# A change to a kernel

A Trainium2 kernel in raw Bass. Each change is traced through the code before it is run; then its result is given, and at the end why.

## The inputs

From the reference program:

~~~python
kernel_name = 'mk_decoder_postln_d1_seqx_r8_d9b96c'
~~~

The reference program's inputs, by name, type and shape:

~~~text
x: float32 [1, 1024, 128]
ctx_1024: float32 [1, 6404, 128]
L0_attn_U: float32 [128, 32]
L0_xattn_Wq: float32 [128, 128]
L0_xattn_bq: float32 [128]
L0_xattn_Wk: float32 [128, 128]
L0_xattn_bk: float32 [128]
L0_xattn_Wv: float32 [128, 128]
L0_xattn_bv: float32 [128]
L0_xattn_Wo: float32 [128, 128]
L0_xattn_bo: float32 [128]
L0_ffn_clip_x: float32 [1]
L0_ffn_clip_down: float32 [1]
L0_ffn_w_gate: float32 [352, 128]
L0_ffn_w_up: float32 [352, 128]
L0_ffn_w_down: float32 [128, 352]
~~~

## The kernel

This version passes the check below. Parts that the changes do not touch are left out, as marked.

~~~python
import math
from contextlib import ExitStack
import concourse.bass as bass
from concourse import mybir
F32 = mybir.dt.float32
BF16 = mybir.dt.bfloat16
I32 = mybir.dt.int32
ALU = mybir.AluOpType
ACT = mybir.ActivationFunctionType
AX = mybir.AxisListType
P = 128
D = 128
R = 32
T = 1024
TQ = T // P
HQ = 512
S = 6404
NT = -(-S // P)
LAST = S - (NT - 1) * P
CT = 3
NC = NT // CT
CK = CT * P
H = 16
DH = D // H
G = 4
NG = H // G
R2 = 2
G2 = G // R2
KR = 59
W2 = P // R2
K_LOAD = 16 * 3 * R2
Q_LOAD = 16 * 4 * R2
BU = 3
KS = 4
BPC = CT * G // BU
NP = 8
VPC = 4
AHEAD = 5
V_AHEAD = 2 * VPC
DVE_ROWS = 5
PHASES = NG * (T // HQ)
LAST_UNITS = (CT - 1) * G + 1
LAST_BPC = LAST_UNITS // BU
BPP = (NC - 1) * BPC + LAST_BPC
BLOCKS = PHASES * BPP
I = 352
IT = -(-I // P)
ISPANS = [(P, 0, 2), (I - 2 * P, 2, 3)]
EPS = 1e-5
QMAX = 127.0
ROUND = 1.5 * 2.0 ** 23
SCORE_LIMIT = 60.0
SCALE = float(DH) ** -0.5
LOG2E = math.log2(math.e)
QSCALE = SCALE * LOG2E
EW = 512
EH = EW // 2
E_BLOCK = BPC - 2
E_UNITS = NC - 2
# ... lines 60 to 62 left out
E_MIN = -116.0
E_STEPS = 12
E_TAKEN = 4
assert NT == NC * CT and 2 * BPC == NP and NC % KS == 1 and NG % KS == 0 and LAST <= P // G
assert LAST_UNITS % BU == 0 and LAST_BPC == 3 and BLOCKS % NP == 0
def decoder_layer(nc, x, ctx_in, U, Wq, bq, Wk, bk, Wv, bv, Wo, bo, clip_x, clip_down,
                  w_gate, w_up, w_down, out, score_limit=SCORE_LIMIT):
    stack = ExitStack()
    with stack:
        def sb(name, shape, dt=F32):
            return stack.enter_context(nc.sbuf_tensor(name, shape, dt))
        def sem(name):
            return stack.enter_context(nc.semaphore(name))
        k_parts_dram = nc.dram_tensor("k_parts_dram", [NC, 3, P, CK], BF16, kind="Internal")
        q_parts_dram = nc.dram_tensor("q_parts_dram", [2, 3, P, HQ], BF16, kind="Internal")
        shift_dram = nc.dram_tensor("shift_dram", [2, NG, 3, G, HQ], BF16, kind="Internal")
        ps = stack.enter_context(nc.psum_tensor("ps", [P, 8, 512], F32))
        ACC = [6, 7]
# ... lines 81 to 118 left out
        ctx_nat = sb("ctx_nat", [P, 4, CT, D])
        ctx_t = sb("ctx_t", [P, 2, CK])
        kf = sb("kf", [P, 2, CK])
        bias_rows = sb("bias_rows", [2, D])
        bias_turned = sb("bias_turned", [2, D])
        k_parts = sb("k_parts", [P, 4, 3, CK], BF16)
        q_parts = sb("q_parts", [P, 2, 3, HQ], BF16)
        qf = sb("qf", [P, 2, HQ])
# ... lines 127 to 132 left out
        v_all = sb("v_all", [P, NT, H, DH + 1])
        k_op = sb("k_op", [P, KS, G2, CK], BF16)
        q_op = sb("q_op", [P, 2, G2, HQ], BF16)
        v_op = sb("v_op", [P, 2, CT, G * (DH + 1)])
# ... lines 137 to 164 left out
        gmax = sb("gmax", [P, 8])
        gmax_row = sb("gmax_row", [1, 2])
        act_s = sb("act_s", [P, 8])
        gu_s = sb("gu_s", [P, 2, IT])
        xq_t = sb("xq_t", [P, T], BF16)
        probs_flat = probs.rearrange("p n u t -> p (n u t)")
        attn_e = probs_flat[:, (NP * BU * 512 - TQ * T):].rearrange("p (j t) -> p j t", j=TQ)
        kr = probs[:, 0].rearrange("p u t -> p (u t)").rearrange("p (k t) -> p k t", k=4)
        hq = k_parts.rearrange("p a b c -> p (a b c)")[:, 0:IT * T].rearrange("p (i t) -> p i t", i=IT)
        silu = attn_e[:, 0:IT, :]
        h_f = attn_e[:, IT:2 * IT, :]
        x2_t = attn_e[:, 2 * IT, :]
        x_loaded, u_loaded, w_loaded, ffn_w_loaded = (
            sem("x_loaded"), sem("u_loaded"), sem("w_loaded"), sem("ffn_w_loaded"))
        ctx_loaded = [sem(f"ctx_loaded{i}") for i in range(4)]
        w_turned, wo_loaded, x1_bo_ready = sem("w_turned"), sem("wo_loaded"), sem("x1_bo_ready")
        consts_ready, pe_consts_ready = sem("consts_ready"), sem("pe_consts_ready")
        dve_step, act_step, pool_step = sem("dve_step"), sem("act_step"), sem("pool_step")
        pe_setup, dve_setup, act_setup = sem("pe_setup"), sem("dve_setup"), sem("act_setup")
        dist_done, attn_e_ready, attn_o_done = sem("dist_done"), sem("attn_e_ready"), sem("attn_o_done")
        ctx_turned, ctx_t_ready = sem("ctx_turned"), sem("ctx_t_ready")
        k_projected, v_projected = sem("k_projected"), sem("v_projected")
        kf_ready, k_hi_ready, k_r_ready, k_mid_ready = (
            sem("kf_ready"), sem("k_hi_ready"), sem("k_r_ready"), sem("k_mid_ready"))
        k_parts_ready, v_ready, k_abs_ready = sem("k_parts_ready"), sem("v_ready"), sem("k_abs_ready")
        k_parts_written = [sem(f"k_parts_written{i}") for i in range(4)]
        q_parts_ready, q_parts_written = sem("q_parts_ready"), sem("q_parts_written")
        zero_shift_written, shift_written = sem("zero_shift_written"), sem("shift_written")
        flag_ready = sem("flag_ready")
        k_loaded = [sem(f"k_loaded{i}") for i in range(KS)]
        q_loaded = [sem("q_loaded0"), sem("q_loaded1")]
        v_staged = sem("v_staged")
        scores_done, probs_ready, values_done = sem("scores_done"), sem("probs_ready"), sem("values_done")
        acc_step, e_step, e_probs = sem("acc_step"), sem("e_step"), sem("e_probs")
        e_pow_ready = sem("e_pow_ready")
        att_ready, o_written = sem("att_ready"), sem("o_written")
        g_k_loaded, g_q_loaded = sem("g_k_loaded"), sem("g_q_loaded")
        g_scores_done, g_max_taken = sem("g_scores_done"), sem("g_max_taken")
        g_turned, g_shift_step = sem("g_turned"), sem("g_shift_step")
        pe_tail, dve_tail, act_tail = sem("pe_tail"), sem("dve_tail"), sem("act_tail")
        out_written = sem("out_written")
        class Chain:
            def __init__(self, engine, semaphore):
                self.engine, self.semaphore, self.count = engine, semaphore, 0
            def step(self, instruction):
                self.count += 1
                instruction.then_inc(self.semaphore, 1)
                self.engine.wait_ge(self.semaphore, self.count)
        x_rows = x.rearrange("a (p j) d -> (a p) j d", j=TQ)
        out_rows = out.rearrange("a (p j) d -> (a p) j d", j=TQ)
        ctx_flat = ctx_in.rearrange("a s d -> (a s) d")
        ctx_rows = ctx_flat[0:(NT - 1) * P, :].rearrange("(p j) d -> p j d", j=NT - 1)
        def row_bc(ap):
            v = ap.rearrange("(a n) -> a n", a=1)
            return bass.AP(v.tensor, v.offset, [[0, P], [1, ap.shape[0]]])
        def e_count(ph, c):
            return ph * E_UNITS + max(c - 1, 0) + 1
        def e_low(ap):
            return ap.bitcast(mybir.dt.int16).rearrange("p (t w) -> p t w", w=2)[:, :, 0]
        block = stack.enter_context(nc.Block())
        def load_k(sp, slot, chunk, group, signal, counter=None, count=None):
            src = k_parts_dram[chunk, 0, group, :]
            rows = P // (NG * R2)
            starts = [sp.snap(src.offset + r * (rows * CK)) for r in range(R2)]
            if counter is not None:
                sp.wait_ge(counter, count)
            for r in range(R2):
                for a, b, parts in ((0, 24, 3), (24, 40, 2), (40, 56, 2)):
                    sp.dma_start(k_op[W2 * r + a:W2 * r + b, slot, :, :].rearrange("p i t -> p (i t)"),
                                 bass.AP(src.tensor, starts[r],
                                         [[P * CK, parts], [G2 * CK, DH], [1, G2 * CK]])
                                 ).then_inc(signal, 16)
        def load_q(sp, slot, half, group_rows, group, signal, counter=None, count=None):
            src = q_parts_dram[half, 0, group_rows, :]
            rows = P // (NG * R2)
            starts = [[sp.snap(src.offset + n * (P * HQ) + r * (rows * HQ)) for r in range(R2)]
                      for n in range(3)]
            if counter is not None:
                sp.wait_ge(counter, count)
            for r in range(R2):
                for n, (a, b, copies) in enumerate(((0, 24, 3), (24, 40, 2), (40, 56, 2))):
                    sp.dma_start(q_op[W2 * r + a:W2 * r + b, slot, :, :].rearrange("p i t -> p (i t)"),
                                 bass.AP(src.tensor, starts[n][r],
                                         [[0, copies], [G2 * HQ, DH], [1, G2 * HQ]])
                                 ).then_inc(signal, 16)
                sp.dma_start(q_op[W2 * r + 56:W2 * r + 59, slot, :, :].rearrange("p i t -> p (i t)"),
                             shift_dram[half, group, :, G2 * r:G2 * r + G2, :].rearrange("j i t -> j (i t)")
                             ).then_inc(signal, 16)
        def general_shift_sp(sp):
            with sp.Fori(0, 2) as half:
                with sp.Fori(0, NG) as g:
                    n = half * NG + g
                    load_q(sp, 0, half, bass.ds(g * 32, 32), g, g_q_loaded, g_turned, n + 1)
                    with sp.Fori(0, NC) as c:
                        load_k(sp, 1, c, bass.ds(g * 32, 32), g_k_loaded,
                               g_scores_done, n * (NC * G) + c * G + 1)
                    dst = shift_dram[half, g, 0, :, :]
                    offsets = [sp.snap(dst.offset + j * (G * HQ)) for j in range(3)]
                    sp.wait_ge(g_shift_step, 5 * n + 5)
                    for j in range(3):
                        sp.dma_start(bass.AP(dst.tensor, offsets[j], [[P, 4], [HQ, G], [1, P]]),
                                     shift_parts[:, j, :]).then_inc(shift_written, 16)
        def general_shift_dve(dve):
            with dve.Fori(0, 2 * NG) as n:
                dve.memset(row_max[:], -3.0e38).then_inc(g_max_taken, 1)
                with dve.Fori(0, NC) as c:
                    for k in range(G):
                        dve.wait_ge(g_scores_done, n * (NC * G) + c * G + (k + 2))
                        dve.wait_ge(g_max_taken, n * (2 * NC * G + 1) + c * (2 * G) + (2 * k + 1))
                        dve.tensor_reduce(chunk_max[:, :, k], ps[:, 0:4, 0:CK], AX.X, ALU.max
                                          ).then_inc(g_max_taken, 1)
                        dve.wait_ge(g_max_taken, n * (2 * NC * G + 1) + c * (2 * G) + (2 * k + 2))
                        dve.tensor_tensor(row_max[:, :, k], row_max[:, :, k], chunk_max[:, :, k],
                                          ALU.max).then_inc(g_max_taken, 1)
                dve.wait_ge(g_turned, n + 2)
                dve.tensor_scalar(shift_f[:, 0, :], ps[0:16, 4, 0:P], -1.0, None, ALU.mult
                                  ).then_inc(g_shift_step, 1)
                dve.wait_ge(g_shift_step, 5 * n + 1)
# ... lines 283 to 292 left out
        def general_shift_pe(pe):
            pe.sem_inc(g_scores_done, 1)
            pe.sem_inc(g_turned, 1)
            with pe.Fori(0, 2 * NG) as n:
                with pe.Fori(0, NC) as c:
                    pe.wait_ge(g_q_loaded, n * Q_LOAD + Q_LOAD)
                    pe.wait_ge(g_k_loaded, n * (K_LOAD * NC) + c * K_LOAD + K_LOAD)
                    for k in range(G):
                        a, i = W2 * (k // G2), k % G2
                        pe.wait_ge(g_max_taken, n * (2 * NC * G + 1) + c * (2 * G) + (2 * k + 1))
                        for j in range(4):
                            last = pe.matmul(ps[:, j, 0:CK], q_op[a:a + KR, 0, i, P * j:P * j + P],
                                             k_op[a:a + KR, 1, i, :], start=True, stop=True)
                        last.then_inc(g_scores_done, 1)
# ... lines 307 to 310 left out
        def _(sp):
            sp.dma_start(x_nat[:], x_rows).then_inc(x_loaded, 16)
            def load_ctx(c0, k):
                sp.dma_start(ctx_nat[:, k % 4], ctx_rows[:, bass.ds((c0 + k) * CT, CT), :]
                             ).then_inc(ctx_loaded[k % 4], 16)
            def store_k(c0, k):
                sp.wait_ge(k_parts_ready, c0 + (k + 1))
                sp.dma_start(k_parts_dram[c0 + k].rearrange("a p t -> p a t"), k_parts[:, k % 4]
                             ).then_inc(k_parts_written[k % 4], 16)
            for k in range(4):
                load_ctx(0, k)
# ... lines 322 to 337 left out
            sp.dma_start(shift_dram[:].rearrange("a g j k t -> (a g) (j k t)"),
                         bass.AP(zeros_bf[0:8, :].tensor, zeros_bf[0:8, :].offset,
                                 [list(zeros_bf[0:8, :].ap[0]), [0, 3 * G], [1, HQ]])
                         ).then_inc(zero_shift_written, 16)
            sp.wait_ge(k_parts_written[0], 16)
            load_k(sp, 0, 0, slice(0, 32), k_loaded[0])
            with sp.Fori(2, NC // 4) as r:
                c0 = r * 4
                for k in range(4):
                    sp.wait_ge(ctx_turned, c0 + (k - 3))
                    load_ctx(c0, k)
                    store_k(c0 - 8, k + 2)
            last = NC - 1
            sp.wait_ge(ctx_turned, last - 3)
            sp.dma_start(ctx_nat[:, 0, 0:CT - 1], ctx_rows[:, last * CT:last * CT + CT - 1, :]
                         ).then_inc(ctx_loaded[0], 16)
            tail = ctx_flat[S - P // G:S, :]
            sp.dma_start(ctx_nat[:, 0, CT - 1],
                         bass.AP(tail.tensor, tail.offset, [[0, G]] + [list(v) for v in tail.ap])
                         ).then_inc(ctx_loaded[0], 16)
            store_k(NC - 9, 2)
            for half in range(2):
                sp.wait_ge(q_parts_ready, half + 1)
                sp.dma_start(q_parts_dram[half].rearrange("a p t -> p a t"), q_parts[:, half]
                             ).then_inc(q_parts_written, 16)
            for c in range(NC - 6, NC - 4):
                store_k(c - c % 4, c % 4)
            sp.wait_ge(zero_shift_written, 16)
            sp.wait_ge(q_parts_written, 32)
            load_q(sp, 0, 0, slice(0, 32), 0, q_loaded[0])
            sp.wait_ge(scores_done, AHEAD)
            for c in range(1, KS):
                load_k(sp, c, c, slice(0, 32), k_loaded[c], k_parts_written[c], 16)
            for c in range(NC - 4, NC):
                store_k(c - c % 4, c % 4)
            def all_written():
                for slot in range(4):
                    sp.wait_ge(k_parts_written[slot], 16 * len(range(slot, NC, 4)))
            sp.wait_ge(flag_ready, 1)
            with sp.If(sp.value_load(flag[0:1, 0:1]) > 0):
                all_written()
                sp.wait_ge(k_loaded[1], K_LOAD)
                general_shift_sp(sp)
                sp.wait_ge(shift_written, 48 * 2 * NG)
                load_q(sp, 0, 0, slice(0, 32), 0, g_q_loaded, g_turned, 2 * NG + 1)
                load_k(sp, 1, 1, slice(0, 32), g_k_loaded, g_scores_done, 2 * NG * NC * G + 1)
            all_written()
            for ph in range(PHASES):
                half, g = divmod(ph, NG)
                f0 = ph * BPP
                def load(slot, before, chunk, group):
                    load_k(sp, slot, chunk, slice(32 * group, 32 * group + 32), k_loaded[slot],
                           scores_done, before + AHEAD)
                with sp.Fori(0, NC // KS - 1) as r:
                    for k in range(KS):
                        load((ph + k) % KS, f0 + r * (KS * BPC) + (k + 1) * BPC, r * KS + (k + KS), g)
                load(ph % KS, f0 + (NC - KS) * BPC, NC - 1, g)
                if ph < PHASES - 1:
                    after = (g + 1) % NG
                    load_q(sp, 1 - ph % 2, (ph + 1) // NG, slice(32 * after, 32 * after + 32), after,
                           q_loaded[1 - ph % 2])
                    for k in range(KS):
                        done = BPP if k == KS - 1 else (NC - KS + k + 1) * BPC
                        load((ph + 1 + k) % KS, f0 + done, k, after)
                if ph:
                    half, g = divmod(ph - 1, NG)
                    sp.wait_ge(att_ready, ph)
                    for k in range(G):
                        sp.dma_start(o_t[32 * g + DH * k:32 * g + DH * k + DH, HQ * half:HQ * half + HQ],
                                     att_rows[32 * k:32 * k + DH, :]).then_inc(o_written, 16)
            sp.wait_ge(dve_tail, TAIL_OUT)
            sp.dma_start(out_rows[:, 0:DVE_ROWS, :], res[:, 0:DVE_ROWS, :]).then_inc(out_written, 16)
            sp.wait_ge(out_written, 32)
        @block.gpsimd
        def _(pool):
            chain = Chain(pool, pool_step)
            chain.step(pool.memset(ident[:], 0.0))
            chain.step(pool.affine_select(out=ident[:], in_=ident[:], compare_op=ALU.not_equal,
                                          fill=1.0, base=0, pattern=[[-1, P]], channel_multiplier=1))
            pool.memset(n_sel[:], 0.0)
            pool.memset(two[:], 2.0)
            pool.memset(y_rhs[:], 0.0)
            chain.step(pool.memset(last_rows[:], 1.0))
# ... lines 421 to 426 left out
            for w, turned in ((wk_sb, wk_turned), (wq_sb, wq_turned), (bias_rows, bias_turned)):
                pool.wait_ge(w_loaded, W_LOADS)
                for r in range(R2):
                    pool.tensor_copy(
                        turned[:].rearrange("p (g r d i) -> p g r d i", g=NG, r=R2, i=G2)[:, :, r],
                        w[:].rearrange("p (g i r d) -> p g r d i", g=NG, r=R2, i=G2)[:, :, r]
                        ).then_inc(w_turned, 1)
            def third_part(c0, k):
                pool.wait_ge(k_mid_ready, c0 + (k + 1))
                pool.tensor_tensor(k_parts[:, k % 4, 2, :], kr[:, k % 4, :], k_parts[:, k % 4, 1, :],
                                   ALU.subtract).then_inc(k_parts_ready, 1)
# ... lines 438 to 444 left out
                                          channel_multiplier=-1))
            pool.memset(zeros_bf[:], 0.0)
            pool.memset(v_all[:, :, :, DH:DH + 1], 1.0)
            chain.step(pool.memset(k_op[:], 1.0))
            pool.tensor_copy(ident_bf[:], ident[:])
            pool.memset(q_op[:], 0.0).then_inc(consts_ready, 1)
            pool.memset(ones_row[:], 1.0)
            pool.memset(ones_sq[:], 1.0).then_inc(probs_ready, 2)
            for k in range(4):
                third_part(4, k)
            with pool.Fori(2, NC // 4) as r:
                for k in range(4):
                    third_part(r * 4, k)
            third_part(NC - 1, 0)
            pool.wait_ge(wo_loaded, 32)
            pool.wait_ge(dve_setup, V_X1)
            pool.tensor_tensor(
                x1_bo[:], x1[:],
                bass.AP(bo_bc[:].tensor, bo_bc[:].offset, [list(bo_bc[:].ap[0]), [0, TQ], [1, D]]),
                ALU.add).then_inc(x1_bo_ready, 1)
            def stage(slot, m, tile, head):
                pool.wait_ge(v_ready, NC + 1)
                pool.wait_ge(values_done, m * VPC + VPC)
                pool.tensor_copy(
                    v_op[:, slot].rearrange("p j (h d) -> p j h d", h=G),
                    v_all[:, bass.ds(tile, CT), head:head + G, :]).then_inc(v_staged, 1)
            def powers(ph, c):
                pool.wait_ge(e_step, E_STEPS * (e_count(ph, c) - 1) + 2)
                pool.tensor_scalar(e_pow[:], e_low(e_t[:]), float(2 ** 23), float(EXP2_LEAD),
                                   ALU.mult, ALU.add).then_inc(e_pow_ready, 1)
            for ph in range(PHASES):
                for c in range(NC):
                    m = ph * NC + c
                    stage(m % 2, m, c * CT, ph % NG * G)
                    if c != 1 and c < NC - 1:
                        powers(ph, c)
        @block.scalar
        def _(act):
            chain = Chain(act, act_step)
            act.dma_start(u_sb[:], U).then_inc(u_loaded, 16)
            act.dma_start(wk_sb[:], Wk).then_inc(w_loaded, 16)
            act.dma_start(bias_rows[0:1, :], bk.rearrange("(a n) -> a n", a=1)).then_inc(w_loaded, 16)
            act.dma_start(bias_rows[1:2, :], bq.rearrange("(a n) -> a n", a=1)).then_inc(w_loaded, 16)
            act.dma_start(wv_sb[:], Wv).then_inc(w_loaded, 16)
            act.dma_start(bv_bc[:], row_bc(bv)).then_inc(w_loaded, 16)
            act.dma_start(wq_sb[:], Wq).then_inc(w_loaded, 16)
            act.wait_ge(dve_setup, V_Y)
            act.activation(y_sq[:], y_rhs[0:R, :], ACT.Square).then_inc(act_setup, 1)
            def turn_ctx(c0, k, first):
                act.wait_ge(ctx_turned, c0 + (k + 1))
                if not (first and k < 2):
                    act.wait_ge(v_projected, c0 + (k - 1))
                act.activation(ctx_t[:, k % 2, :], ps[:, k % 2, 0:CK], ACT.Copy).then_inc(ctx_t_ready, 1)
            def whole(c0, k, first):
                act.wait_ge(k_projected, c0 + (k + 1))
                if not (first and k < 2):
                    act.wait_ge(k_r_ready, c0 + (k - 1))
                act.activation(kf[:, k % 2, :], ps[:, 2 + k % 2, 0:CK], ACT.Identity,
                               bias=bias_cols[:, 0:1]).then_inc(kf_ready, 1)
            def first_part(c0, k, first):
                if not first:
                    act.wait_ge(k_parts_written[k % 4], c0 * 4 + 16 * (k // 4))
                act.wait_ge(kf_ready, c0 + (k + 1))
                act.activation(k_parts[:, k % 4, 0, :], kf[:, k % 2, :], ACT.Copy
                               ).then_inc(k_hi_ready, 1)
            def second_part(c0, k):
                act.wait_ge(k_r_ready, c0 + (k + 1))
                act.activation(k_parts[:, k % 4, 1, :], kr[:, k % 4, :], ACT.Copy
                               ).then_inc(k_mid_ready, 1)
            def prepare(c0, k, first, fresh):
                if not fresh or k >= 1:
                    if first and k == 1:
                        act.wait_ge(dve_setup, V_BIAS)
                    whole(c0, k - 1, first)
                turn_ctx(c0, k, first)
                if not fresh or k >= 1:
                    first_part(c0, k - 1, first)
                if not fresh or k >= 2:
                    second_part(c0, k - 2)
# ... lines 524 to 561 left out
            act.wait_ge(k_parts_ready, NC)
            def exponentials(b, count, columns=BU * 512):
                act.wait_ge(scores_done, count)
                bank = BU * (b % 2)
                act.activation(probs[:, b % NP].rearrange("p u t -> p (u t)")[:, 0:columns],
                               ps[:, bank:bank + BU, :].rearrange("p u t -> p (u t)")[:, 0:columns],
                               ACT.Exp, scale=1.0 / LOG2E).then_inc(probs_ready, 1)
            def shared(s):
                return BU * 512 - EW if s == E_BLOCK else BU * 512
            for ph in range(PHASES):
                f = ph * BPP
                for s in range(BPC):
                    exponentials(f + s, f + (s + 1 + AHEAD), shared(s))
                for s in range(BPC, 2 * BPC):
                    exponentials(f + s, f + (s + 1 + AHEAD))
                with act.Fori(0, E_UNITS // 2) as r:
                    for s in range(2 * BPC, 4 * BPC):
                        exponentials(f + s, r * (2 * BPC) + (f + s + 1 + AHEAD), shared(s % BPC))
                for s in range((NC - 1) * BPC, BPP):
                    exponentials(f + s, f + (s + 1 + AHEAD))
            act.wait_ge(pe_tail, TAIL_ATT_T)
            act.activation(o_t[32 * (NG - 1):P, HQ:T], ps[32 * (NG - 1):P, 1, :], ACT.Copy
                           ).then_inc(act_tail, 1)
            act.preload_act_table(ACT.Sqrt)
            def norm(signal, target):
                act.wait_ge(dve_tail, signal)
                for j in range(DVE_ROWS, TQ):
                    last = act.activation(target[:, j, :], res[:, j, :], ACT.Identity,
                                          scale=rstd[:, j:j + 1], bias=shift[:, j:j + 1])
                return last
# ... lines 592 to 615 left out
        def spread(dve, js):
            for j in js:
                last = dve.bn_stats(stats[:, j, :], res[:, j, :])
            return last
        def moments(dve):
            for j in range(TQ):
                last = dve.bn_aggr(mean_var[:, j, :], stats[:, j, :])
            return last
        def normalise(dve, target, js):
            for j in js:
                last = dve.tensor_scalar(target[:, j, :], res[:, j, :], mean_var[:, j, 0:1],
                                         rstd[:, j:j + 1], ALU.subtract, ALU.mult)
            return last
        @block.vector
        def _(dve):
# ... lines 631 to 637 left out
            dve.tensor_copy(bias_cols[:, 0:1], ps[:, 5, 0:1])
            dve.tensor_scalar(bias_cols[:, 1:2], ps[:, 5, 1:2], QSCALE, None, ALU.mult
                              ).then_inc(dve_setup, 1)
            dve.tensor_copy(y_lhs[0:R, :], ps[0:R, 6:8, :].rearrange("p b t -> p (b t)")
                            ).then_inc(dve_setup, 1)
            def split(c0, k, first, between=None):
                kk = k % 2
                dve.wait_ge(v_projected, c0 + (k + 1))
                dve.tensor_tensor(
                    v_all[:, bass.ds((c0 + k) * CT, CT), :, 0:DH],
                    ps[:, 4 + kk, 0:CK].rearrange("p (j h d) -> p j h d", j=CT, d=DH),
                    bass.AP(bv_bc[:].tensor, bv_bc[:].offset,
                            [list(bv_bc[:].ap[0]), [0, CT], [DH, H], [1, DH]]),
                    ALU.add).then_inc(v_ready, 1)
                dve.wait_ge(kf_ready, c0 + (k + 1))
                dve.tensor_reduce(k_abs[:, bass.ds(c0 + k, 1)], kf[:, kk, :], AX.X, ALU.max,
                                  apply_absolute_value=True).then_inc(k_abs_ready, 1)
                if between is not None:
                    between()
                dve.wait_ge(k_hi_ready, c0 + (k + 1))
# ... lines 658 to 670 left out
            def ffn_weights():
# ... lines 672 to 677 left out
                for rows, a, b in ISPANS:
                    dve.tensor_scalar(w_gu_scale[0:rows, :, a:b], w_gu_max[0:rows, :, a:b], 1.0 / QMAX,
                                      None, ALU.mult)
                chain.step(dve.tensor_scalar(w_dn_s[:, 1:2], w_dn_s[:, 0:1], 1.0 / QMAX, None, ALU.mult))
                for rows, a, b in ISPANS:
                    dve.reciprocal(w_gu_inv[0:rows, :, a:b], w_gu_scale[0:rows, :, a:b])
# ... lines 684 to 693 left out
                for w, _, q in each:
                    last = dve.tensor_scalar(q, w, ROUND, None, ALU.subtract)
                dve.tensor_scalar(dn_diag[:], ident[:], w_dn_s[:, 1:2], None, ALU.mult)
                chain.step(last)
            ffn_weights()
# ... lines 699 to 725 left out
            dve.wait_ge(act_setup, ACT_SIG)
            chain.step(dve.tensor_scalar(sig[:], sig[:], 1.0, None, ALU.add))
            chain.step(dve.reciprocal(sig[:], sig[:]))
            chain.step(dve.tensor_scalar(sig[:], sig[:], 1.0 / QMAX, None, ALU.mult))
            split(4, 3, False)
            with dve.Fori(2, NC // 4) as r:
                for k in range(4):
                    split(r * 4, k, False)
            def largest():
                dve.wait_ge(k_abs_ready, NC)
                dve.tensor_reduce(kq_max[:, 0:1], k_abs[:], AX.X, ALU.max)
                chain.step(dve.tensor_reduce(kq_max[:, 1:2], q_abs[:], AX.X, ALU.max))
                dve.tensor_tensor(kq_max[:, 2:3], kq_max[:, 0:1], kq_max[:, 1:2], ALU.mult
                                  ).then_inc(dve_setup, 1)
# ... lines 740 to 745 left out
            chain.step(dve.tensor_reduce(bound[:, H:H + 1], bound[:, 0:H], AX.X, ALU.max))
            dve.tensor_scalar(flag[:], bound[:, H:H + 1], score_limit * LOG2E, None, ALU.is_gt
                              ).then_inc(flag_ready, 1)
            dve.wait_ge(flag_ready, 1)
            with dve.If(dve.value_load(flag[0:1, 0:1]) > 0):
                general_shift_dve(dve)
            dve.tensor_tensor(v_all[:, NT - 1].rearrange("p (g k) d -> p g k d", k=G),
                              v_all[:, NT - 1].rearrange("p (g k) d -> p g k d", k=G),
                              bass.AP(last_rows[:].tensor, last_rows[:].offset,
                                      [list(last_rows[:].ap[0]), [0, NG], [1, G], [0, DH + 1]]),
                              ALU.mult).then_inc(v_ready, 1)
            def add_acc(ph):
                dve.wait_ge(values_done, V_AHEAD + VPC * NC * (ph + 1))
                acc_chain.step(dve.tensor_copy(acc_sb[:], ps[:, ACC[0], :]))
                acc_chain.step(dve.tensor_tensor(acc_sb[:], acc_sb[:], ps[:, ACC[1], :], ALU.add))
            acc_chain = Chain(dve, acc_step)
            halves = (slice(0, EH), slice(EH, EW))
            def take(ph, c):
                block = ph * BPP + c * BPC + E_BLOCK
                bank = BU * (block % 2) + BU - 1
                done = E_STEPS * (e_count(ph, c) - 1)
                dve.wait_ge(scores_done, block + 1 + AHEAD)
                for cols in halves:
                    score = ps[:, bank, 512 - EW + cols.start:512 - EW + cols.stop]
# ... lines 770 to 794 left out
            def turn_acc():
                acc_chain.step(dve.transpose(acc_t[:].rearrange("p n d -> p (n d)"), acc_sb[:]))
                acc_chain.step(dve.reciprocal(att_rden[:], acc_t[:, :, DH]))
                acc_chain.step(dve.tensor_tensor(
                    acc_t[:, :, 0:DH], acc_t[:, :, 0:DH],
                    bass.AP(att_rden[:].tensor, att_rden[:].offset,
                            [list(att_rden[:].ap[0]), [1, HQ // R], [0, DH]]), ALU.mult))
# ... lines 802 to 815 left out
            for b in range(2):
# ... lines 817 to 822 left out
                if b == 0:
                    add_acc(PHASES - 1)
                    dve.wait_ge(pe_tail, TAIL_ACC_T)
                    turned = ps[:, 0, :].rearrange("p (j k d) -> p j k d", j=4, k=G)
                    acc_chain.step(dve.reciprocal(last_rden[:], turned[:, :, :, DH]))
                    rden = last_rden[:].rearrange("p j k -> p (j k)")
                    dve.tensor_tensor(
                        last_att[:], turned[:, :, :, 0:DH],
                        bass.AP(rden.tensor, rden.offset, [list(rden.ap[0]), [G, 4], [1, G], [0, DH]]),
                        ALU.mult).then_inc(att_ready, 1)
                    dve.wait_ge(pe_tail, TAIL_DN_BC)
# ... lines 834 to 844 left out
            def norm(std, target):
                dve.wait_ge(act_tail, std)
                chain.step(dve.reciprocal(rstd[:], rstd[:]))
                dve.scalar_tensor_tensor(out=shift[:], in0=mean_var[:, :, 0], scalar=-1.0, in1=rstd[:],
                                         op0=ALU.mult, op1=ALU.mult).then_inc(dve_tail, 1)
                normalise(dve, target, range(DVE_ROWS)).then_inc(dve_tail, 1)
            norm(ACT_STD2, x2)
            dve.wait_ge(dve_tail, TAIL_X2)
            dve.wait_ge(act_tail, ACT_X2)
            def global_scale(column, signal):
                dve.wait_ge(pe_tail, signal)
                dve.tensor_reduce(gmax_row[:, column:column + 1], ps[0:1, 2, 0:P], AX.X, ALU.max
                                  ).then_inc(dve_tail, 1)
                dve.wait_ge(pe_tail, signal + 1)
                chain.step(dve.tensor_scalar(act_s[:, 2 * column:2 * column + 1], ps[:, 2, P:P + 1],
                                             sig[:, column:column + 1], None, ALU.mult))
                dve.reciprocal(act_s[:, 2 * column + 1:2 * column + 2],
                               act_s[:, 2 * column:2 * column + 1]).then_inc(dve_tail, 1)
# ... lines 863 to 869 left out
            for rows, a, b in ISPANS:
                dve.tensor_scalar(gu_s[0:rows, :, a:b], w_gu_scale[0:rows, :, a:b],
                                  act_s[0:rows, 0:1], None, ALU.mult)
            dve.wait_ge(act_tail, ACT_XR)
            chain.step(dve.tensor_scalar(xq_t[:, HQ:T], x2_t[:, HQ:T], ROUND, QMAX, ALU.subtract,
                                         ALU.min))
            dve.tensor_scalar(xq_t[:], xq_t[:], -QMAX - 1.0, None, ALU.max).then_inc(dve_tail, 1)
            for rows, a, b in ISPANS:
                for i in range(a, b):
# ... lines 879 to 894 left out
            for rows, i in ((P, 0), (P, 1), (I - 2 * P, 2)):
                if i:
                    dve.wait_ge(act_tail, ACT_HR + i - 1)
                chain.step(dve.tensor_scalar(hq[0:rows, i, :], h_f[0:rows, i, :], ROUND, QMAX,
                                             ALU.subtract, ALU.min))
                dve.tensor_scalar(hq[0:rows, i, :], hq[0:rows, i, :], -QMAX - 1.0, None, ALU.max
                                  ).then_inc(dve_tail, 1)
            for b in range(2):
                js = slice(4 * b, 4 * b + 4)
                dve.wait_ge(pe_tail, TAIL_DOWN + b)
                chain.step(dve.scalar_tensor_tensor(
                    out=res[:, js, :], in0=ps[:, b, :].rearrange("p (j d) -> p j d", j=4),
                    scalar=act_s[:, 2:3],
                    in1=bass.AP(dn_bc[:].tensor, dn_bc[:].offset, [list(dn_bc[:].ap[0]), [0, 4], [1, D]]),
                    op0=ALU.mult, op1=ALU.mult))
                chain.step(dve.tensor_tensor(res[:, js, :], res[:, js, :], x2[:, js, :], ALU.add))
# ... lines 911 to 915 left out
        def _(pe):
# ... lines 917 to 926 left out
            last.then_inc(pe_setup, 1)
            pe.wait_ge(w_turned, 3 * R2)
            pe.transpose(ps[:, 5, 0:2], bias_turned[:], ident[0:2, 0:2]).then_inc(pe_setup, 1)
            def turn(c0, k, first):
                pe.wait_ge(ctx_loaded[k % 4], c0 * 4 + 16)
                if not (first and k < 2):
                    pe.wait_ge(ctx_t_ready, c0 + (k - 1))
                for j in range(CT):
                    last = pe.transpose(ps[:, k % 2, P * j:P * j + P], ctx_nat[:, k % 4, j, :], ident[:])
                last.then_inc(ctx_turned, 1)
            def project(c0, k, first):
                pe.wait_ge(ctx_t_ready, c0 + (k + 1))
                if not (first and k < 2):
                    pe.wait_ge(kf_ready, c0 + (k - 1))
                    pe.wait_ge(v_ready, c0 + (k - 1))
                pe.matmul(ps[:, 2 + k % 2, 0:CK], wk_turned[:], ctx_t[:, k % 2, :],
                          start=True, stop=True).then_inc(k_projected, 1)
                for j in range(CT):
                    last = pe.matmul(ps[:, 4 + k % 2, P * j:P * j + P],
                                     ctx_t[:, k % 2, P * j:P * j + P], wv_sb[:], start=True, stop=True)
                last.then_inc(v_projected, 1)
            def prepare(c0, k):
                turn(c0, k, False)
                project(c0, k - 1, False)
# ... lines 951 to 969 left out
            def attend(j):
                pe.wait_ge(attn_e_ready, j + 1)
                for b in range(2):
                    last = pe.matmul(ps[:, 4 + b, :], x_nat[:, j, :], attn_e[:, j, HQ * b:HQ * b + HQ],
                                     start=(j == 0), stop=(j == TQ - 1), skip_group_check=True)
                if j == TQ - 1:
                    last.then_inc(attn_o_done, 1)
# ... lines 977 to 1014 left out
            pe.matmul(ps[:, ACC[1], :], ident_bf[:], k_op[:, 1].rearrange("p i t -> p (i t)")[:, 0:HQ],
                      start=True, stop=True).then_inc(scores_done, AHEAD)
            pe.wait_ge(ctx_loaded[0], 16 * (NC // 4) + 32)
            pe.wait_ge(ctx_t_ready, NC - 2)
# ... lines 1019 to 1026 left out
            with pe.If(pe.value_load(flag[0:1, 0:1]) > 0):
                general_shift_pe(pe)
                pe.wait_ge(g_q_loaded, Q_LOAD * (2 * NG + 1))
                pe.wait_ge(g_k_loaded, K_LOAD * (2 * NG * NC + 1))
            pe.wait_ge(v_ready, NC)
            pe.wait_ge(kf_ready, NC)
            def score(kslot, q, bank, j, k, a):
                i, r = divmod(k, R2)
                return pe.matmul(ps[a:a + P // G, bank, :],
                                 k_op[W2 * r:W2 * r + KR, kslot, i, P * j + a:P * j + a + P // G],
                                 q_op[W2 * r:W2 * r + KR, q, i, :], start=True, stop=True,
                                 skip_group_check=True)
            def scores(kslot, q, ph, last_chunk, s):
                banks = [BU * ((ph * BPP + s) % 2) + u for u in range(BU)]
                packed = last_chunk and s == LAST_BPC - 1
                if packed:
                    for k in range(0, G, R2):
                        score(kslot, q, banks[BU - 1], CT - 1, k, P // G * k)
                for u in range(BU - packed):
                    j, k = divmod(s * BU + u, G)
                    for a in range(0, P, P // G):
                        last = score(kslot, q, banks[u], j, k, a)
                if packed:
                    for k in range(1, G, R2):
                        last = score(kslot, q, banks[BU - 1], CT - 1, k, P // G * k)
                last.then_inc(scores_done, 1)
            def values(slot, first_block, j, last_chunk, count=1, first=False, a=0, b=HQ):
                packed = last_chunk and j == CT - 1
                for k in range(G):
                    block, u = divmod(j * G + (0 if packed else k), BU)
                    for h in range(R2):
                        if packed and h != k // G2:
                            continue
                        last = pe.matmul(ps[32 * k:32 * k + DH + 1, ACC[h], a:b],
                                         v_op[W2 * h:W2 * h + W2, slot, j, (DH + 1) * k:(DH + 1) * (k + 1)],
                                         probs[W2 * h:W2 * h + W2, (first_block + block) % NP, u, a:b],
                                         start=first, stop=True, skip_group_check=True)
                last.then_inc(values_done, count)
            def chunk(ph, c, i=None, reach=0):
                m = ph * NC + c
                q = ph % 2
                f = ph * BPP + c * BPC
                def at(count, step):
                    return count if i is None else pe.to_reg(i * (reach * step) + count)
                def wait(signal, count):
                    if i is not None:
                        pe.wait_ge(consts_ready, 1)
                    pe.wait_ge(signal, count)
                for s in range(LAST_BPC if c == NC - 1 else BPC):
                    if s == 0 and c:
                        wait(e_step, at(E_STEPS * (e_count(ph, c - 1) - 1) + E_TAKEN,
                                        E_STEPS))
                    wait(probs_ready, at(f + s + 1, BPC))
                    scores(m % KS, q, ph, c == NC - 1, s)
                    if s == 2 and m + 1 < PHASES * NC:
                        wait(k_loaded[(m + 1) % KS], at(K_LOAD * ((m + 1) // KS + 1), K_LOAD // KS))
                    if m == 0:
                        continue
                    slot = 1 - m % 2
                    if s == 0:
                        wait(v_staged, at(m, 1))
                    if c == 0:
                        if s < CT:
                            values(slot, f - LAST_BPC, s, True, count=2 if s == 1 else 1)
                    elif c == NC - 1:
                        if s == 2:
                            pe.wait_ge(e_probs, 2 * e_count(ph, c - 1))
                        values(slot, f - BPC, s, False, count=2 if s == 1 else 1)
                    elif s == 0:
                        if c == 1 and ph:
                            pe.wait_ge(acc_step, ACC_STEPS * (ph - 1) + 2)
                        values(slot, f - BPC, 0, False, first=c == 1)
                    elif s == 3:
                        wait(e_probs, at(2 * e_count(ph, c - 1), 2))
                        values(slot, f - BPC, 2, False)
                    else:
                        values(slot, f - BPC, 1, False, a=(s - 1) * (HQ // 2), b=s * (HQ // 2))
            pe.wait_ge(k_loaded[0], K_LOAD)
            for ph in range(PHASES):
                pe.wait_ge(q_loaded[ph % 2], Q_LOAD * (ph // 2 + 1))
                chunk(ph, 0)
                chunk(ph, 1)
                with pe.Fori(0, (NC - 5) // KS) as i:
                    for c in range(2, 2 + KS):
                        chunk(ph, c, i, KS)
                for c in range(NC - 3, NC):
                    chunk(ph, c)
            def project_out(half):
                for st in range(4):
                    j = 4 * half + st
                    last = pe.matmul(ps[:, WO_BANKS[half], P * st:P * st + P],
                                     o_t[:, P * j:P * j + P], wo_sb[:], start=True, stop=True)
                last.then_inc(pe_tail, 1)
            pe.wait_ge(o_written, 16 * G * NG)
            pe.wait_ge(probs_ready, BLOCKS + 1)
            project_out(0)
            pe.wait_ge(v_staged, PHASES * NC)
            for j in range(CT):
                pe.wait_ge(probs_ready, BLOCKS + min(j + 1, 2))
                values((PHASES * NC - 1) % 2, BLOCKS - LAST_BPC, j, True, count=2 if j == 1 else 1)
            pe.wait_ge(acc_step, LAST_ACC)
            for j in range(4):
# ... lines 1129 to 1142 left out
            last.then_inc(pe_tail, 1)
            pe.wait_ge(att_ready, PHASES)
            for st in range(4):
                last = pe.matmul(ps[32 * (NG - 1):P, 1, P * st:P * st + P],
                                 last_att[:, st].rearrange("p k d -> p (k d)"), ident[:],
                                 start=True, stop=True)
            last.then_inc(pe_tail, 1)
            pe.wait_ge(act_tail, 1)
            pe.wait_ge(o_written, 16 * G * (PHASES - 1))
            project_out(1)
            pe.wait_ge(dve_tail, TAIL_X2)
            pe.wait_ge(act_tail, ACT_X2)
            for j in range(TQ):
                pe.transpose(ps[:, j // 4, P * (j % 4):P * (j % 4) + P], x2[:, j, :], ident[:])
            def spread_max(column, at, first):
                pe.wait_ge(dve_tail, at)
                pe.transpose(ps[0:1, 2, 0:P], gmax[:, column:column + 1], ident[:]).then_inc(pe_tail, 1)
                pe.wait_ge(dve_tail, at + 1)
                pe.matmul(ps[:, 2, P:P + 1], ones_row[:], gmax_row[:, first:first + 1], start=True,
                          stop=True).then_inc(pe_tail, 1)
# ... lines 1163 to 1184 left out
W_LOADS = 16 * 6
FFN_LOADS = 16 * 7
SETUP_XT, SETUP_YT, SETUP_BIAS, SETUP_NROW, SETUP_NCOL, SETUP_OT, SETUP_X1T = 1, 2, 3, 4, 5, 6, 7
SETUP_Q = 8
SETUP_BOUND = 10
ACC_STEPS = 5
LAST_ACC = ACC_STEPS * (PHASES - 1) + 2
V_XT, V_Y, V_BIAS, V_YL, V_NROW, V_NORMS, V_RES, V_VAR, V_X1, V_KQ = 1, 2, 3, 4, 5, 6, 7, 8, 9, 10
ACT_SIG, ACT_OT, ACT_STD1, ACT_X1T, ACT_Q = 2, 3, 4, 5, 6
TAIL_WO, TAIL_ACC_T, TAIL_ATT_T = (1, 6), 2, 5
TAIL_DN_BC, TAIL_W_T, TAIL_MAX2, TAIL_GU, TAIL_MAX3, TAIL_DOWN = 3, 4, 7, 9, 15, 17
WO_BANKS = [2, 6]
TAIL_VAR2, TAIL_NORM2, TAIL_X2, TAIL_GM2, TAIL_S2, TAIL_XQ = 4, 7, 8, 9, 11, 12
TAIL_GU_FREE = 12
TAIL_GM3, TAIL_S3, TAIL_HQ, TAIL_VAR3, TAIL_NORM3, TAIL_OUT = 16, 18, 19, 22, 23, 24
ACT_STD2, ACT_X2, ACT_XR, ACT_SILU, ACT_HR, ACT_STD3, ACT_OUT = 2, 3, 4, 5, 8, 10, 11
_INS = ['x', 'ctx_1024', 'L0_attn_U', 'L0_xattn_Wq', 'L0_xattn_bq', 'L0_xattn_Wk', 'L0_xattn_bk',
        'L0_xattn_Wv', 'L0_xattn_bv', 'L0_xattn_Wo', 'L0_xattn_bo', 'L0_ffn_clip_x',
        'L0_ffn_clip_down', 'L0_ffn_w_gate', 'L0_ffn_w_up', 'L0_ffn_w_down']
def kernel(**inputs):
# ... lines 1205 to 1210 left out
    for name in _INS:
        a = _np.ascontiguousarray(inputs[name])
        arrays[f"in_{name}_dram"] = a
        args.append(nc.dram_tensor(f"in_{name}_dram", a.shape, _mybir.dt.from_np(a.dtype),
                                   kind="ExternalInput").ap())
    args.append(nc.dram_tensor("out_0_dram", (1, T, D), F32, kind="ExternalOutput").ap())
# ... lines 1217 to 1220 left out
~~~

## The check

Each version is built for the chip and then run in the instruction-level simulator with its race detector on. The run must end, and the outputs must be finite and agree with the reference within bounds. A version can fail by a data race, a semaphore race, a deadlock, NaN or inf, wrong values, a read of memory that it has not written, or a refusal by the build. The simulator fills memory that was never written with NaN and refuses most reads of bytes that still belong to an earlier tile.

## Change 1, to the kernel above

~~~diff
--- before.py
+++ after.py
@@ -192,6 +192,7 @@
         zero_shift_written, shift_written = sem("zero_shift_written"), sem("shift_written")
         flag_ready = sem("flag_ready")
         k_loaded = [sem(f"k_loaded{i}") for i in range(KS)]
+        k_second_loaded = [sem(f"k_second_loaded{i}") for i in range(KS)]
         q_loaded = [sem("q_loaded0"), sem("q_loaded1")]
         v_staged = sem("v_staged")
         scores_done, probs_ready, values_done = sem("scores_done"), sem("probs_ready"), sem("values_done")
@@ -222,13 +223,13 @@
         def e_low(ap):
             return ap.bitcast(mybir.dt.int16).rearrange("p (t w) -> p t w", w=2)[:, :, 0]
         block = stack.enter_context(nc.Block())
-        def load_k(sp, slot, chunk, group, signal, counter=None, count=None):
+        def load_k(sp, slot, chunk, group, signal, counter=None, count=None, halves=range(R2)):
             src = k_parts_dram[chunk, 0, group, :]
             rows = P // (NG * R2)
-            starts = [sp.snap(src.offset + r * (rows * CK)) for r in range(R2)]
+            starts = {r: sp.snap(src.offset + r * (rows * CK)) for r in halves}
             if counter is not None:
                 sp.wait_ge(counter, count)
-            for r in range(R2):
+            for r in halves:
                 for a, b, parts in ((0, 24, 3), (24, 40, 2), (40, 56, 2)):
                     sp.dma_start(k_op[W2 * r + a:W2 * r + b, slot, :, :].rearrange("p i t -> p (i t)"),
                                  bass.AP(src.tensor, starts[r],
@@ -367,7 +368,8 @@
             load_q(sp, 0, 0, slice(0, 32), 0, q_loaded[0])
             sp.wait_ge(scores_done, AHEAD)
             for c in range(1, KS):
-                load_k(sp, c, c, slice(0, 32), k_loaded[c], k_parts_written[c], 16)
+                load_k(sp, c, c, slice(0, 32), k_loaded[c], k_parts_written[c], 16,
+                       range(R2 if c < KS - 1 else 1))
             for c in range(NC - 4, NC):
                 store_k(c - c % 4, c % 4)
             def all_written():
@@ -387,7 +389,7 @@
                 f0 = ph * BPP
                 def load(slot, before, chunk, group):
                     load_k(sp, slot, chunk, slice(32 * group, 32 * group + 32), k_loaded[slot],
-                           scores_done, before + AHEAD)
+                           scores_done, before + AHEAD, range(1))
                 with sp.Fori(0, NC // KS - 1) as r:
                     for k in range(KS):
                         load((ph + k) % KS, f0 + r * (KS * BPC) + (k + 1) * BPC, r * KS + (k + KS), g)
@@ -472,9 +474,19 @@
                 pool.wait_ge(e_step, E_STEPS * (e_count(ph, c) - 1) + 2)
                 pool.tensor_scalar(e_pow[:], e_low(e_t[:]), float(2 ** 23), float(EXP2_LEAD),
                                    ALU.mult, ALU.add).then_inc(e_pow_ready, 1)
+            def load_second(m):
+                ph, c = divmod(m + KS - 1, NC)
+                slot, g = (m + KS - 1) % KS, ph % NG
+                load_k(pool, slot, c, slice(32 * g, 32 * g + 32), k_second_loaded[slot], scores_done,
+                       m // NC * BPP + m % NC * BPC + AHEAD, range(1, R2))
+            pool.wait_ge(scores_done, AHEAD)
+            for slot in range(4):
+                pool.wait_ge(k_parts_written[slot], 16 * len(range(slot, NC, 4)))
             for ph in range(PHASES):
                 for c in range(NC):
                     m = ph * NC + c
+                    if m <= PHASES * NC - KS:
+                        load_second(m)
                     stage(m % 2, m, c * CT, ph % NG * G)
                     if c != 1 and c < NC - 1:
                         powers(ph, c)
@@ -1079,7 +1091,12 @@
                     wait(probs_ready, at(f + s + 1, BPC))
                     scores(m % KS, q, ph, c == NC - 1, s)
                     if s == 2 and m + 1 < PHASES * NC:
-                        wait(k_loaded[(m + 1) % KS], at(K_LOAD * ((m + 1) // KS + 1), K_LOAD // KS))
+                        n, half_load = (m + 1) // KS, K_LOAD // R2
+                        n += (m + 1) % KS == KS - 1
+                        wait(k_loaded[(m + 1) % KS], at(half_load * ((m + 1) // KS + 1)
+                                                        + half_load * ((m + 1) % KS < KS - 1), half_load // KS))
+                        if n:
+                            wait(k_second_loaded[(m + 1) % KS], at(half_load * n, half_load // KS))
                     if m == 0:
                         continue
                     slot = 1 - m % 2
~~~

### Trace

1. The diff, in order.
 - New semaphores `k_second_loaded[0..3]`.
 - `load_k` gains `halves`. `starts` becomes a dict, and the DMA loop runs over `halves`.
 - The SP preload of chunks 1..3 keeps both halves for 1 and 2, and only half 0 for 3.
 - The SP steady `load` carries half 0 only.
 - Pool gains `load_second(m)`, a wait on `scores_done`, four waits on `k_parts_written`, and one call per chunk before `stage`.
 - PE changes its count on `k_loaded` and adds a wait on `k_second_loaded`.

2. Constants. NT = 51, NC = 17, BPC = 4, BPP = 16*4+3 = 67, PHASES = 8, so there are 136 chunks and BLOCKS = 536. `K_LOAD` is 16*3*2 = 96 and `half_load` is 48. One half is three DMAs of 16, which is 48. The Trainium skill's page on DMA engines says that only the full increment of 16 per DMA means the data landed, so each count must be the whole sum.

3. Are the `k_loaded` counts right?
 - Slots 0, 1 and 2 get 96 first, then 48 per load. Use number u (from 0) needs 96+48u. The code gives 48*(u+1)+48, which is the same.
 - Slot 3 gets 48 every time, and the code gives 48*(u+1).
 - Trips: m+1 = 1 gives 96. m+1 = 3 gives 48. m+1 = 4 gives 48*2+48 = 144. m+1 = 135 (slot 3, u = 33) gives 48*34 = 1632, and slot 3 receives 34 loads (3, 7, ..., 135).
 - The initial `pe.wait_ge(k_loaded[0], K_LOAD)` needs 96, and chunk 0 is loaded by `load_k(sp, 0, 0, slice(0, 32), k_loaded[0])` with default halves. The counts agree.

4. Are the `k_second_loaded` counts right? Slots 0..2 take their first Pool load for u = 1, so n = u. Slot 3 takes its first for u = 0, so n = u+1, and the line `n += (m + 1) % KS == KS - 1` gives that. For m+1 = 1 and 2, n = 0 and no wait is emitted; both halves were in `k_loaded`. For m+1 = 3, n = 1, so 48. For m+1 = 4, n = 1, so 48. Inside the Fori, the step is 12 and `at` forms i*(4*12)+count, 48 per trip, one load per slot per trip. Trip i = 2 with c = 2 in phase 0 means chunk m+1 = 11: 48+96 = 144, and slot 3 has had chunks 3, 7 and 11. The `if n` test never differs between trips, since the first loop chunk already has n = 1.

5. Does Pool load the right chunk into the right slot? `divmod(m + 3, 17)` gives the phase and chunk; the slot is (m+3)%4. m = 0 loads chunk 3 into slot 3; m = 14 loads phase 1 chunk 0 (global 17) into slot 1, where PE reads 17%4 = 1. SP loads the same with (ph+1+k)%4 = 1. m = 132 loads global 135, the last; the guard `m <= PHASES * NC - KS` is 132. The group is ph%4, equal to SP's `after`. Every use has both halves.

6. Can Pool overwrite a slot still being read? The slot of chunk m+3 last held chunk m-1. The wait is for 67*(m//17)+4*(m%17)+5, which counts all blocks before chunk m plus the initial 5. For m = 1 that is 9: chunk 0's four blocks. For m = 17 it is 72: the 67 blocks of phase 0. SP's corresponding loads wait for the same numbers: chunk 4 at 4+5 and phase-1 chunk 3 at `BPP`+5. The last matmul of a block carries the increment, and the TensorE page says that matmuls complete in program order. No overlap remains.

7. Do the two queues write the same bytes? SP half 0 covers partitions 0..55. Pool half 1 covers 64..119. The ones in rows 56..58 and 120..122 come from `chain.step(pool.memset(k_op[:], 1.0))`, whose completion Pool waits for before any of its DMAs. Slots 0..2 had half 1 first written by SP under `k_loaded`; PE waits for 96 there, then scores, and Pool follows those scores. Ordered as well.

8. Is the DRAM source written when Pool reads? The four waits demand 16*5, 16*4, 16*4 and 16*4, the totals of stores 0..16 per slot. No further store increments those semaphores, so the waits can be met only by all of them.

9. Can the general-shift branch clash? It writes k_op slot 1 and reads it with `g_k_loaded`. Pool's m = 0 load touches slot 3 only. Its m = 1 load waits for 9, which PE gives only after the branch. SP's `k_loaded[1]` wait of 96 still holds, since chunk 1 keeps both halves. The restore of chunk 1 uses default halves as well. Middle lines of `general_shift_dve` and `general_shift_pe` are left out.

10. Does Pool's new blocking form a cycle?
 - Trip m waits for chunk m-1's scores. Those need chunk m-1's K (Pool trip m-4), chunk m's K at s = 2 (trip m-3), `v_staged` m-1 (`stage(m-2)`), and `e_probs` for chunk m-3 or m-4 (powers of an earlier trip). At s = 0 they also need `e_step` of chunk m-2 or m-3, which needs only earlier Pool trips. All lie before trip m.
 - `powers` in trip m-1 needs block 2 of chunk m-1, and that block's scores need none of trip m-1. `stage(m)` already needs values issued in chunk m-1.
 - The first wait for 5 comes from PE's setup matmul. Pool has by then issued all third parts and `x1_bo`; nothing printed makes PE wait on a later Pool action. `take` and some PE setup lines are left out. The queue moves on.

11. Two loads in flight on one semaphore? The next Pool load for a slot follows the scores of the previous content, which PE started only after the full 48. Each slot has its own semaphore, and only Pool increments it, so counts cannot mix.

12. Legality. Pool's DMA copies bf16 to bf16 with no cast or transpose, which the software path allows. Rows are 768 contiguous elements, 16 or 24 per DMA. `pool.snap` takes a static offset, as SP's static loads do. Four semaphores are added; by the names printed they stay below the 256 on the core, of which some are reserved. PE's loop forms four more `to_reg` values per trip on top of about thirty; register reuse there is not visible.

13. Weighing. No fault was found. The riskiest new access is Pool's DMA into partitions 64..119 of a rotating k_op slot. It is closed before by `m // NC * BPP + m % NC * BPC + AHEAD` and after by `wait(k_second_loaded[(m + 1) % KS], ...)`. The remaining doubt is register use on PE or unseen lines. The forecast is that the version passes.

Verdict before the run: it passes the check (chance of passing: 88 in 100).

### Result

The version passed the check. It also gave the right result on a Trainium2 chip.

## Why change 1 passed

A near version failed with a data race:

~~~text
RaceCondition: Single-core race (core 0)
READ(k_op) without proper synchronization with prior op WRITE(k_op) that updates k_second_loaded3 to 16, but this READ only waited on k_second_loaded3 >= 0. The prior op is SDMA packets on SWDGE queue 0 (qPoolDynamic) engines 5,6,7 (#9 on engine 0).
Prior Instruction I-1257 :  PL DMACopy wait:S[scores_done]>=21 out=[dt.bfloat16@k_op_set+198912:[[3072, 24], [1, 1], [1, 768]]] in=[dt.bfloat16@k_parts_dram_set+1038336:[[49152, 3], [768, 8], [1, 768]]] queue=qPoolDynamic mode=Copy oob_is_err=True cce_op=AluOpType.bypass single_packet=False ant_dge_precooked=False  update:S[k_second_loaded3]+=16
[cut]
~~~

From that version to this one:

~~~diff
--- before.py
+++ after.py
@@ -369,5 +369,6 @@
             sp.wait_ge(scores_done, AHEAD)
             for c in range(1, KS):
-                load_k(sp, c, c, slice(0, 32), k_loaded[c], k_parts_written[c], 16)
+                load_k(sp, c, c, slice(0, 32), k_loaded[c], k_parts_written[c], 16,
+                       range(R2 if c < KS - 1 else 1))
             for c in range(NC - 4, NC):
                 store_k(c - c % 4, c % 4)
@@ -479,4 +480,5 @@
                 load_k(pool, slot, c, slice(32 * g, 32 * g + 32), k_second_loaded[slot], scores_done,
                        m // NC * BPP + m % NC * BPC + AHEAD, range(1, R2))
+            pool.wait_ge(scores_done, AHEAD)
             for slot in range(4):
                 pool.wait_ge(k_parts_written[slot], 16 * len(range(slot, NC, 4)))
@@ -484,5 +486,5 @@
                 for c in range(NC):
                     m = ph * NC + c
-                    if 1 <= m <= PHASES * NC - KS:
+                    if m <= PHASES * NC - KS:
                         load_second(m)
                     stage(m % 2, m, c * CT, ph % NG * G)
@@ -1091,5 +1093,7 @@
                     if s == 2 and m + 1 < PHASES * NC:
                         n, half_load = (m + 1) // KS, K_LOAD // R2
-                        wait(k_loaded[(m + 1) % KS], at(K_LOAD + half_load * n, half_load // KS))
+                        n += (m + 1) % KS == KS - 1
+                        wait(k_loaded[(m + 1) % KS], at(half_load * ((m + 1) // KS + 1)
+                                                        + half_load * ((m + 1) % KS < KS - 1), half_load // KS))
                         if n:
                             wait(k_second_loaded[(m + 1) % KS], at(half_load * n, half_load // KS))
~~~

The easiest place to break is PE's wait inside the `Fori`. `chunk(0, 2, i, KS)` is traced once with m = 2, and all three trips reuse it, so `if n` is decided once for chunks 3, 7 and 11.

In the near version n = (m+1)//KS = 3//4 = 0 there. No wait on `k_second_loaded[3]` was emitted for any of these trips. That was harmless for chunk 3, which SP loaded whole, but not for chunk 7.

The message shows this. Its Pool write waits for `scores_done` >= 21 = 4*4+5, so m = 4 and chunk 7. The source offset 1038336 is 7*147456 + 6144, the second half of chunk 7. The read had waited only for `k_second_loaded3 >= 0`. The message does not print the reader; likely a PE score matmul.

Here `if m <= PHASES * NC - KS` lets Pool load chunk 3 too, and `range(R2 if c < KS - 1 else 1)` takes that half from SP. `n += (m + 1) % KS == KS - 1` gives n = 1. The wait is then 48, 96 and 144 on the three trips. Chunks 1 and 2, the only uses with n = 0, are waited for in the peeled `chunk(0, 0)` and `chunk(0, 1)`.

The rule comes from code and message: a Python condition in a traced loop body holds for every trip. The DMA page adds that only the full increment means data landed.

The trace in hindsight. The forecast was right. Step 4 decided it: it recounted 48 for chunk 3 and 144 for chunk 11, and noted that "the first loop chunk already has n = 1", which is exactly where the near version had 0. Steps 3, 5 and 6 recount correctly: 1632 for the last slot 3 wait, divmod(135, 17) for the last load, 9 and 72 for reuse. Step 10 rested partly on the left-out `take` and PE setup lines, and step 12 guessed at register use. The clean run and the chip result settle both doubts for this program, the general-shift branch of step 9 excepted if the drawn inputs do not take it.

To carry over. When a wait is emitted under a Python condition inside a runtime loop body, evaluate the condition for the first trip and check that later trips need no wait that it drops. This matters when later loads move to another queue with its own semaphore and the first loads stay.
